# A change to a kernel

A Trainium2 kernel in raw Bass. Each change is traced through the code before it is run; then its result is given, and at the end why.

## The inputs

The reference program's inputs, by name, type and shape:

~~~text
x: float32 [1, 1024, 128]
ctx_1024: float32 [1, 6404, 128]
L0_attn_norm_w: float32 [128]
L0_attn_op_w: float32 [128, 128]
L0_attn_op_b: float32 [128]
L0_attn_f_in_w: float32 [514, 64]
L0_attn_f_conv_w: float32 [384, 4]
L0_attn_f_conv_b: float32 [384]
L0_attn_f_dt_bias: float32 [2]
L0_attn_f_A_log: float32 [2]
L0_attn_f_D: float32 [2]
L0_attn_f_gnorm_w: float32 [128]
L0_attn_f_outp_w: float32 [64, 128]
L0_attn_b_in_w: float32 [514, 64]
L0_attn_b_conv_w: float32 [384, 4]
L0_attn_b_conv_b: float32 [384]
L0_attn_b_dt_bias: float32 [2]
L0_attn_b_A_log: float32 [2]
L0_attn_b_D: float32 [2]
L0_attn_b_gnorm_w: float32 [128]
L0_attn_b_outp_w: float32 [64, 128]
L0_xattn_gamma_media: float32 [128]
L0_xattn_beta_media: float32 [128]
L0_xattn_gamma_lat: float32 [128]
L0_xattn_beta_lat: float32 [128]
L0_xattn_Wq: float32 [128, 1024]
L0_xattn_bq: float32 [1024]
L0_xattn_Wkv: float32 [128, 2048]
L0_xattn_bkv: float32 [2048]
L0_xattn_Wo: float32 [1024, 128]
L0_xattn_bo: float32 [128]
L0_ffn_ln_gamma: float32 [128]
L0_ffn_ln_beta: float32 [128]
L0_ffn_router_w: float32 [128, 8]
L0_ffn_gate_up_w: float32 [8, 128, 1024]
L0_ffn_down_w: float32 [8, 512, 128]
L0_ffn_shared_gate_up_w: float32 [128, 256]
L0_ffn_shared_down_w: float32 [128, 128]
~~~

## The kernel

This version passes the check below. Parts that the changes do not touch are left out, as marked.

~~~python
import numpy as np
from contextlib import ExitStack
import concourse.bass as bass
from concourse import mybir
F32, F16, U32 = mybir.dt.float32, mybir.dt.float16, mybir.dt.uint32
ACT, ALU, AX = mybir.ActivationFunctionType, mybir.AluOpType, mybir.AxisListType
P = 128
D = 128
T = 1024
TC = T // P
CTX = 6404
CC = CTX // P
LEFT = CTX - CC * P
HD = 64
H = 8
E, F, FS = 8, 512, 128
EPS = 1e-5
NCH = 1 + TC + CC
LAT0, CTX0 = 1, 1 + TC
QB = 512
NBLK = H * T // QB
# ... lines 22 to 24 left out
XS, WS, HS = 16.0, 64.0, 4.0
# ... lines 26 to 36 left out
RING = 4
UPS = DOWNS = 3
DOWN0 = 2 + UPS
NPART = 6
HT = TC // 2
# ... lines 42 to 67 stand in the diff
    def __init__(self, i, k):
        self.i, self.k = i, k
def step_number(j, st):
    return NS * j + 6 * st.i + (LOOP0 + st.k) if isinstance(st, Turn) else NS * j + st
def place_of(st):
    return (LOOP0 + st.k, st.i) if isinstance(st, Turn) else (st, 0)
# ... lines 74 to 78 left out
def layer(nc, a, out):
    ctx = ExitStack()
    with ctx:
# ... lines 82 to 84 left out
        def sem(name):
            sems[name] = ctx.enter_context(nc.semaphore(name))
            return sems[name]
        def carve(arena):
            at = [0]
            def take(shape, dt=F32, p=P):
                n = int(np.prod(shape))
                words = n if dt != F16 else (n + 1) // 2
                v = arena[0:p, at[0]:at[0] + words]
                at[0] += words
                assert at[0] <= arena.shape[1], (at[0], arena.shape)
                if dt != F32:
                    v = v.bitcast(dt)
                if len(shape) > 1:
                    names = "abcde"[:len(shape)]
                    v = v.rearrange(f"p ({' '.join(names)}) -> p {' '.join(names)}",
                                    **{k: s for k, s in zip(names, shape)})
                return v
            return take
        PS = ctx.enter_context(nc.psum_tensor("PS", [P, 8, 512], F32))
        z_arena = sb("z_arena", [P, 4 * NCH * P // 2])
        take = carve(z_arena)
        Zhi, Zlo = take([NCH, P], F16), take([NCH, P], F16)
        ZThi, ZTlo = take([NCH * P], F16), take([NCH * P], F16)
        take = carve(z_arena)
# ... lines 110 to 112 left out
        take = carve(z_arena)
        xfT_1 = take([QB])
        xfhi_1, xflo_1 = take([QB], F16), take([QB], F16)
        hhi, hlo = take([2, 4, QB], F16), take([2, 4, QB], F16)
        shi, slo = take([QB], F16), take([QB], F16)
        gcl, sil, hid = take([RING, QB]), take([RING, QB]), take([RING, QB])
        xf_1 = take([HT, D])
        p_arena = sb("p_arena", [P, CC * P])
        take = carve(p_arena)
        ctx_sb = take([CC, P])
        take = carve(p_arena)
# ... lines 124 to 129 stand in the diff
        Wkv, Wo = take([2 * H * D]), take([H, D])
        take = carve(a_arena)
        A = take([4, 4, QB], F16)
        w_arena = sb("w_arena", [P, 15744])
        take = carve(w_arena)
        GUhi, GUlo = take([E, 2 * F], F16), take([E, 2 * F], F16)
        DNhi, DNlo = take([E, 4, D], F16), take([E, 4, D], F16)
# ... lines 137 to 139 left out
        take = carve(w_arena)
# ... lines 141 to 158 left out
        take = carve(ah_arena)
        AHhi, AHlo = take([H, 2, D], F16), take([H, 2, D], F16)
        take = carve(ah_arena)
        xs2 = take([TC, 2, 2, HD])
        VO = sb("VO", [P, H, 2, D + 2])
        wt_arena = sb("wt_arena", [P, 2 * 5 * P])
        take = carve(wt_arena)
# ... lines 166 to 169 left out
        take = carve(wt_arena)
        WT = take([2, 5 * P])
        take = carve(wt_arena)
        xfhi_0, xflo_0 = take([QB], F16), take([QB], F16)
        lg, cb, cb2 = take([2, HT, E]), take([2, HT, E]), take([2, HT, E])
        mx8, ix8, ixf = take([2, HT, 8]), take([2, HT, 8], U32), take([2, HT, 8])
        ex, wts = take([2, HT]), take([2, 2, HT])
        yi, ui = take([2 * HT], U32), take([2 * HT])
        AH32 = sb("AH32", [P, 2, D])
        acc = sb("acc", [P, TC, D])
        m_arena = sb("m_arena", [P, T])
        take = carve(m_arena)
        Bm, Xw = take([2, 2, P]), take([2, 2, P])
        take = carve(m_arena)
        zl = take([TC, D])
        take = carve(m_arena)
        xf_0, xfT_0 = take([HT, D]), take([QB])
        xf, xfT, xfhi, xflo = (xf_0, xf_1), (xfT_0, xfT_1), (xfhi_0, xfhi_1), (xflo_0, xflo_1)
        R0, R00 = sb("R0", [1, 2, QB]), sb("R00", [1, 2, QB])
        I32, J32, ones, Epat = (sb(n, [P, P]) for n in ("I32", "J32", "ones", "Epat"))
        I16, J16 = sb("I16", [P, P], F16), sb("J16", [P, P], F16)
# ... lines 191 to 204 left out
        iota8 = sb("iota8", [P, E])
        rw = sb("rw", [P, E])
        rt = sb("rt", [P, 6, TC])
        V = {n: vecs[:, i:i + 1] for i, n in enumerate(
# ... lines 209 to 214 left out
        consts = sem("consts")
# ... lines 216 to 226 left out
        diag_ready, ss_ps, yo_used = sem("diag_ready"), sem("ss_ps"), sem("yo_used")
# ... lines 228 to 234 left out
        a_ps, a_hi, a_lo, r0_done = sem("a_ps"), sem("a_hi"), sem("a_lo"), sem("r0_done")
        mx_done, mx_read, m_col, m_neg, m_row = sem("mx_done"), sem("mx_read"), sem("m_col"), sem("m_neg"), sem("m_row")
        row_sum, row_hi, row_lo = sem("row_sum"), sem("row_hi"), sem("row_lo")
        qk_done, hi_ready, p32_ready, lo_ready = sem("qk_done"), sem("hi_ready"), sem("p32_ready"), sem("lo_ready")
        pv_done, u_evac, o_ps, o_rd, o_acc = sem("pv_done"), sem("u_evac"), sem("o_ps"), sem("o_rd"), sem("o_acc")
        w_scaled, w_head = sem("w_scaled"), sem("w_head")
# ... lines 241 to 247 stand in the diff
        def heads_of(v):
            return v.rearrange("p (h d) -> p h d", h=2)
        def doubled(v):
            return heads_of(v).unsqueeze(2).to_broadcast([P, 2, 2, HD])
# ... lines 252 to 261 left out
        for q, m in enumerate(dirs):
            lo, hi = HD * q, HD * q + HD
# ... lines 264 to 296 left out
        def halves_of(bank, at=0):
# ... lines 298 to 314 left out
        def row_bank(b):
            return 4 if isinstance(b, int) and b == 0 else 6
        def left_columns(zt):
# ... lines 318 to 323 stand in the diff
            for hi, lo in (dst[0:2], dst[2:4]):
                if len(hi.shape) == 3:
                    hi, lo = (x.rearrange("p i d -> p (i d)") for x in (hi, lo))
                for o in range(0, hi.shape[1], piece):
                    w = min(piece, hi.shape[1] - o)
# ... lines 329 to 331 left out
        def _(sp):
# ... lines 333 to 336 left out
            for s_part, part in zip(ld_ctx, ct):
                sp.dma_start(*part).then_inc(s_part, 16)
            loads(sp, ld_mw, mw)
            loads(sp, ld_aw, aw)
            sp.dma_start(Wq, a["Wq"]).then_inc(ld_b, 16)
# ... lines 342 to 347 stand in the diff
            sp.wait_ge(zlT_v, 2)
            sp.wait_ge(z_lo, N_HI + 1)
            for e in range(E + 1):
                if e >= 2:
                    sp.wait_ge(stage_used, NPART * (e - 1))
                b = stage[:, e % 2]
                if e < E:
                    sp.dma_start(b[:, 0:2 * F], a["gate_up_w"][e]).then_inc(ld_st[e % 2], 16)
                    sp.dma_start(b[:, 2 * F:].rearrange("p (i d) -> p i d", i=4),
                                 a["down_w"][e].rearrange("(i p) d -> p i d", p=P)).then_inc(ld_st[e % 2], 16)
# ... lines 358 to 363 stand in the diff
            sp.wait_ge(stored, 16 * TC)
        @block.gpsimd
        def _(pool):
            g = nc.gpsimd
            n = [0]
            def settle(ins):
                n[0] += 1
                ins.then_inc(pool_step, 1)
                pool.wait_ge(pool_step, n[0])
# ... lines 373 to 375 left out
            g.affine_select(out=J32[:], in_=J32[:], compare_op=ALU.not_equal, fill=1.0, base=1 - P,
                            pattern=[[1, P]], channel_multiplier=1)
            settle(g.affine_select(out=I32[:], in_=I32[:], compare_op=ALU.not_equal, fill=1.0, base=0,
                                   pattern=[[-1, P]], channel_multiplier=1))
# ... lines 380 to 465 left out
            for e in range(E + 1):
                pool.wait_ge(ld_st[e % 2], 32 * (e // 2) + 32)
                pairs = (GUhi[:, e], GUlo[:, e], DNhi[:, e], DNlo[:, e]) if e < E else (SGhi, SGlo, SDhi, SDlo)
                for k, (src, hi, lo) in enumerate(stage_parts(e % 2, pairs)):
                    n_piece = NPART * e + k + 1
                    g.tensor_scalar(src, src, WS, 0.0, ALU.mult, ALU.add).then_inc(w_scaled, 1)
                    pool.wait_ge(w_scaled, n_piece)
                    g.tensor_copy(hi, src).then_inc(w_head, 1)
                    pool.wait_ge(w_head, n_piece)
                    g.tensor_tensor(lo, src, hi, ALU.subtract).then_inc(stage_used, 1)
# ... lines 476 to 491 stand in the diff
            def root(k):
                act.wait_ge(sq_in, k)
# ... lines 494 to 591 left out
            def wide_act(h):
# ... lines 593 to 595 left out
                s.copy(WT[:, h % 2, 0:3 * P], PS[:, W_BANKS(h)[0], 0:3 * P]).then_inc(wt_sb, 1)
                act.wait_ge(wt_ps, 2 * h + 2)
                s.copy(WT[:, h % 2, 3 * P:5 * P], PS[:, W_BANKS(h)[1], 0:2 * P]).then_inc(wt_sb, 1)
            def joint_act(h):
                act.wait_ge(ah_ps, h + 1)
                b = PS[:, W_BANKS(h)[2], :].rearrange("p (k g d) -> p k g d", k=2, g=2)
# ... lines 602 to 607 stand in the diff
            def turned_keys(i, dst, done):
                c0, w = (KV_GROUPS + [(0, 1)])[i]
                bank = high_bank(i) if dst is ZThi else low_bank(i)
                act.wait_ge(zt_ps, (0 if dst is ZThi else N_KEYS) + i + 1)
                if c0:
                    s.copy(dst[:, c0 * P:(c0 + w) * P], PS[:, bank, 0:w * P]).then_inc(done, 1)
# ... lines 614 to 710 left out
            def silu(u, k):
                act.wait_ge(f_clip, u + 1)
                if not (isinstance(u, int) and u < RING):
                    act.wait_ge(f_hid, u + (1 - RING))
                s.activation(sil[:, k % RING], gcl[:, k % RING], ACT.Silu, scale=1 / (XS * WS)).then_inc(f_silu, 1)
            def high(u, k, dst, freed):
# ... lines 717 to 754 stand in the diff
            v = nc.vector
            n = [0]
            def settle(ins):
                n[0] += 1
                ins.then_inc(dve_step, 1)
                dve.wait_ge(dve_step, n[0])
            def inv_root(k, w, var, mul=1.0, add=EPS, twice=False):
                first = v.tensor_scalar(rs[:, 0, 0:w], var, mul, add, ALU.mult, ALU.add)
                if twice:
                    first = v.tensor_scalar(rs[:, 0, w:2 * w], var, 1.0 + EPS, EPS * EPS, ALU.mult, ALU.add)
# ... lines 765 to 914 left out
            for c in range(TC):
# ... lines 916 to 935 left out
                elif c == 4:
                    dve.wait_ge(ld_mw, N_MW)
                    v.scalar_tensor_tensor(out=x_sb, in0=x_sb, scalar=2.0, in1=opb[:].unsqueeze(1).to_broadcast([P, TC, D]),
                                           op0=ALU.mult, op1=ALU.add)
                elif c == 5:
                    dve.wait_ge(ld_aw, N_AW)
                    for g, k in enumerate("ml"):
# ... lines 943 to 948 stand in the diff
            dve.wait_ge(out_evac, TC)
            dve.wait_ge(z_scaled, CC + 1)
            v.memset(zl[:, :, 0:1], ZS)
            dve.wait_ge(ss_ps, 1)
# ... lines 953 to 1075 left out
            def turned_low(half):
                dve.wait_ge(xf_hi, half + 1)
                v.scalar_tensor_tensor(out=xflo[half], in0=xfT[half], scalar=XS, in1=xfhi[half], op0=ALU.mult,
                                       op1=ALU.subtract).then_inc(xf_lo, 1)
            def route(half, piece):
                m, l = mx8[:, half], lg[:, half]
                wide = lambda x: x.unsqueeze(2).to_broadcast([P, HT, E])
                if piece == 0:
                    for t in range(HT):
                        last = v.max(m[:, t], l[:, t])
                    settle(last)
                elif piece == 1:
                    for t in range(HT):
                        last = v.max_index(ix8[:, half, t], m[:, t], l[:, t])
                    settle(last)
                elif piece == 2:
                    v.tensor_copy(ixf[:, half], ix8[:, half])
                    v.tensor_tensor(ex[:, half].unsqueeze(2), m[:, :, 1:2], m[:, :, 0:1], ALU.subtract).then_inc(rt_v, 1)
                elif piece == 3:
                    dve.wait_ge(rt_a, half + 1)
                    settle(v.tensor_scalar(wts[:, half, 0], ex[:, half], 1.0, HS * WS, ALU.add, ALU.mult))
                    settle(v.reciprocal(wts[:, half, 0], wts[:, half, 0]))
                    settle(v.tensor_tensor(wts[:, half, 1], wts[:, half, 0], ex[:, half], ALU.mult))
                elif piece < 6:
                    k, dst = piece - 4, (cb, cb2)[piece - 4][:, half]
                    settle(v.tensor_tensor(dst, iota8[:].unsqueeze(1).to_broadcast([P, HT, E]),
                                           ixf[:, half, :, k:k + 1].to_broadcast([P, HT, E]), ALU.is_equal))
                    settle(v.tensor_tensor(dst, dst, wide(wts[:, half, k]), ALU.mult))
                else:
                    settle(v.tensor_tensor(cb[:, half], cb[:, half], cb2[:, half], ALU.add))
# ... lines 1106 to 1179 left out
            project_acc(NBLK - 1, 0)
            project_acc(NBLK - 1, 1)
            def clip(u, k):
                dve.wait_ge(f_gate, u + 1)
                if not (isinstance(u, int) and u < RING):
# ... lines 1185 to 1282 stand in the diff
                last = v.bn_aggr(mv[:, t, :], st6[:, t, :])
            settle(last)
            inv_root(4, HT, mv[:, 0:HT, 1])
            for t in ALL_TILES:
                norm_row(xf[1][:, t, :], acc[:, HT + t, :], t).then_inc(fin, 1)
        @block.tensor
        def _(pe):
            t = nc.tensor
            def mm(o, l, r, start=True, stop=True):
                return t.matmul(o, l, r, start=start, stop=stop)
# ... lines 1293 to 1679 left out
            def turned_low(i):
                c0, w = (KV_GROUPS + [(0, 1)])[i]
                pe.wait_ge(z_lo, (c0 - CTX0 + w - 1) // HIW + 2 if c0 else 1)
                if i >= 1:
                    pe.wait_ge(zt_lo, i if low_bank(i) == low_bank(i - 1) else i - 1)
                turned_keys(i, Zlo, low_bank(i))
# ... lines 1686 to 1731 left out
            def gate_up(u, k, hi, lo, at, o, half):
                if o == 0 and u >= 2:
                    pe.wait_ge(f_clip, u - 1)
                if o == 1 and u >= UPS:
                    pe.wait_ge(f_hid, u + 1 - UPS)
                xh, xl = xfhi[half], xflo[half]
                bank, c = PS[:, 2 + u % UPS if o else u % 2], slice(at, at + P)
                mm(bank, hi[:, c], xh, stop=False)
                mm(bank, hi[:, c], xl, start=False, stop=False)
                mm(bank, lo[:, c], xh, start=False).then_inc((f_gate, f_up)[o], 1)
            def down(n, ready, hid_hi, hid_lo, his, los):
                pe.wait_ge(f_lo, ready)
                if n >= DOWNS:
                    pe.wait_ge(dn_acc, n + 1 - DOWNS)
                o = PS[:, DOWN0 + n % DOWNS, 0:P]
                for i in range(len(his)):
                    mm(o, hid_hi[i], his[i], start=i == 0, stop=False)
# ... lines 1749 to 1784 stand in the diff
                    pe.wait_ge(xf_lo, 2)
                else:
                    pe.wait_ge(stage_used, NPART * E + 2)
                for o in range(2):
# ... lines 1789 to 1818 stand in the diff
    "L0_xattn_beta_lat": "beta_lat", "L0_xattn_Wq": "Wq", "L0_xattn_bq": "bq", "L0_xattn_Wkv": "Wkv",
# ... lines 1820 to 1824 left out
def kernel(**inputs):
# ... lines 1826 to 1830 left out
    def dram(name):
        x = _np.ascontiguousarray(inputs[name])
        arrays[f"in_{name}"] = x
        return nc.dram_tensor(f"in_{name}", x.shape, mybir.dt.from_np(x.dtype), kind="ExternalInput").ap()
# ... lines 1835 to 1840 left out
~~~

## The check

Each version is built for the chip and then run in the instruction-level simulator with its race detector on. The run must end, and the outputs must be finite and agree with the reference within bounds. A version can fail by a data race, a semaphore race, a deadlock, NaN or inf, wrong values, a read of memory that it has not written, or a refusal by the build. The simulator fills memory that was never written with NaN and refuses most reads of bytes that still belong to an earlier tile.

## Change 1, to the kernel above

~~~diff
--- before.py
+++ after.py
@@ -42,26 +42,33 @@
 UNITS = 1 + 4 * E
 def unit_of(half, e, i):
     return UNITS * half + 1 + 4 * e + i
-def tile_of(half, e, t):
-    if half:
-        return 42 + 4 * e + t
-    return 4 + 4 * e + t if isinstance(e, int) and e == 0 else 9 + t if isinstance(e, int) and e == 1 else 6 + 4 * e + t
+def tile_of(e, t):
+    if isinstance(e, int) and e < 4:
+        return (4, 9, 14, 19)[e] + t
+    return 25 + 4 * (e - 4) + t
 def shared_tile(half, t):
-    return 38 * half + t
-TURNED, ROUTED = 8, 13
-NTILES = tile_of(1, E - 1, HT - 1) + 1
+    return 41 * half + t
+TURNED, ROUTED, COUNTED, ROWS = 8, 13, 18, (23, 24)
+NTILES = shared_tile(1, HT - 1) + 1
 ALL_TILES = range(HT)
-def tiles_at(half, e, i):
+SLOTS = 15
+ROW = 2 * D + 4
+def tiles_at(e, i):
     plain = {0: ([("own", -2, 2)], [("own", -2, 3)]), 1: ([], []), 2: ([], [("own", -1, 0)]), 3: ([], [("own", -1, 1)])}
-    first = {(0, 0): {0: ([], []), 2: ([("shared", 0, 0)], [("shared", 0, 1)]), 3: ([("shared", 0, 2)], [("shared", 0, 3)])},
-             (0, 1): {0: ([], [])},
-             (0, 2): {1: ([], [("turned", 0, 0)])},
-             (0, 3): {1: ([], [("routed", 0, 0)])},
-             (1, 0): {0: ([], []), 1: ([], [("other", E - 1, 0)]), 2: ([], [("other", E - 1, 1)]),
-                      3: ([("other", E - 1, 2)], [("other", E - 1, 3)])},
-             (1, 1): {0: ([("shared", 0, 0)], [("shared", 0, 1)]), 1: ([("shared", 0, 2)], [("shared", 0, 3)])}}
-    return first.get((half, e) if isinstance(e, int) else None, {}).get(i, plain[i])
+    first = {0: {0: ([], []), 2: ([("shared", 0, 0)], [("shared", 0, 1)]), 3: ([("shared", 0, 2)], [("shared", 0, 3)])},
+             1: {0: ([], [])},
+             2: {1: ([], [("turned", 0, 0)])},
+             3: {1: ([], [("routed", 0, 0)])},
+             4: {1: ([], [("counted", 0, 0)])},
+             5: {1: ([("rows", 0, 0)], [("rows", 1, 0)])}}
+    return first.get(e, {}).get(i, plain[i])
 BEFORE_SHARED = ([("other", E - 2, 2)], [("other", E - 2, 3)])
+BEHIND_SHARED = {0: ([("other", E - 1, 0)], [("other", E - 1, 1)]), 1: ([("other", E - 1, 2)], [("other", E - 1, 3)]),
+                 2: ([("shared", 0, 0), ("shared", 0, 1)], [("shared", 0, 2), ("shared", 0, 3)])}
+def unit_of_slots(i):
+    return UNITS + 1 + i
+def up_bank(u):
+    return 2 + u % UPS if u <= UNITS else 2 + (u + 1) % 2
 def is_latent(chunk):
     return LAT0 <= chunk < CTX0
 class Turn:
@@ -124,6 +131,19 @@
         Phi, Plo = take([3, 2 * QB], F16), take([3, 2 * QB], F16)
         P32 = take([2, 2 * QB])
         U_sb = take([2, QB])
+        take = carve(p_arena)
+        xrow = take([2, HT, ROW], F16)
+        xg_sb = take([SLOTS, ROW], F16)
+        xt, yw = take([3, 2, P], F16), take([3, 2, P], F16)
+        Cs, slot_iota, zrow = take([3, QB], F16), take([QB], F16), take([P], F16)
+        tokid, oh, cnt = take([HT]), take([2, HT, E]), take([HT, E])
+        rk, pf, place_in, pr = take([2, HT, E]), take([HT, E]), take([HT, E]), take([2, HT, E])
+        posf, posu = take([2, HT]), take([2, HT], U32)
+        ntu, ntf, incl, begin = take([E], U32), take([E]), take([E]), take([E])
+        reach, etf, etu = take([SLOTS, E]), take([SLOTS]), take([SLOTS], U32)
+        xrow_f = xrow.rearrange('p k t n -> p (k t n)').bitcast(F32).rearrange('p (k t n) -> p k t n', k=2, t=HT)
+        xg_f = xg_sb.rearrange('p i n -> p (i n)').bitcast(F32).rearrange('p (i n) -> p i n', i=SLOTS)
+        xg_dram = nc.dram_tensor("xg_dram", (SLOTS * P, ROW // 2), F32, kind="Internal").ap()
         a_arena = sb("a_arena", [P, 4 * 4 * QB // 2])
         take = carve(a_arena)
         zs_b = take([TC, P])
@@ -241,7 +261,12 @@
         xf_ready, xfT_ps, xfT_v, xf_hi, xf_lo = sem("xf_ready"), sem("xfT_ps"), sem("xfT_v"), sem("xf_hi"), sem("xf_lo")
         rt_ps, rt_read, rt_v, rt_a = sem("rt_ps"), sem("rt_read"), sem("rt_v"), sem("rt_a")
         f_gate, f_up, f_clip, f_silu, f_hid, f_hi, f_lo = (sem(n) for n in ("f_gate", "f_up", "f_clip", "f_silu", "f_hid", "f_hi", "f_lo"))
-        dn_ps, dn_acc, last_lo = sem("dn_ps"), sem("dn_acc"), sem("last_lo")
+        dn_ps, dn_acc = sem("dn_ps"), sem("dn_acc")
+        xg_zero, strict_ready, slot_consts = sem("xg_zero"), sem("strict_ready"), sem("slot_consts")
+        cnt_ready, et_ready, rows_ready = sem("cnt_ready"), sem("et_ready"), sem("rows_ready")
+        sent = sem("sent")
+        xg_ld = [sem(f"xg_ld{k}") for k in range(3)]
+        xt_ps, xt_sb, c_ready, y_ps, y_hi, y_lo, comb_ps = (sem(n) for n in ("xt_ps", "xt_sb", "c_ready", "y_ps", "y_hi", "y_lo", "comb_ps"))
         acc_ready = sem("acc_ready")
         fin, stored, sq_st = sem("fin"), sem("stored"), sem("sq_st")
         block = ctx.enter_context(nc.Block())
@@ -318,6 +343,10 @@
             return zt[:, 0:96].rearrange("p (g n) -> p g n", n=32)[:, :, 0:LEFT]
         def W_BANKS(h):
             return (4, 5, 6 + h % 2) if h < EARLY else (6, 7, 5)
+        SLOT_PARTS = [range(0, 3), range(3, 9), range(9, SLOTS)]
+        hh_hi, hh_lo = (h.rearrange("p a i n -> p (a i) n") for h in (hhi, hlo))
+        def part_of(i):
+            return [i in r for r in SLOT_PARTS].index(True)
         def stage_parts(par, dst):
             piece = 256
             at = 0
@@ -342,6 +371,9 @@
             sp.dma_start(brow[0:1, :], bcast_row(a["bq"], 1)).then_inc(ld_b, 16)
             sp.dma_start(brow[1:3, :], a["bkv"].rearrange("(r n) -> r n", r=2)).then_inc(ld_b, 16)
             loads(sp, ld_fv, fv)
+            sp.wait_ge(consts, 2)
+            sp.dma_start(xg_dram.rearrange("(p i) n -> p (i n)", p=P),
+                         VO[:].rearrange("p h g n -> p (h g n)")[:, 0:SLOTS * ROW // 2]).then_inc(xg_zero, 16)
             sp.wait_ge(z_lo, 1)
             sp.dma_start(Zhi[32:32 + LEFT, 0, :], Zlo[0:LEFT, 0, :]).then_inc(left_st, 16)
             sp.dma_start(Zhi[64:64 + LEFT, 0, :], Zhi[0:LEFT, 0, :]).then_inc(left_st, 16)
@@ -358,6 +390,10 @@
                 else:
                     sp.dma_start(b[:, 0:2 * FS], a["shared_gate_up_w"]).then_inc(ld_st[e % 2], 16)
                     sp.dma_start(b[:, 2 * FS:2 * FS + D], a["shared_down_w"]).then_inc(ld_st[e % 2], 16)
+            sp.wait_ge(sent, 16 * 2 * HT)
+            for k, r in enumerate(SLOT_PARTS):
+                sp.dma_start(xg_f[:, r.start:r.stop, :],
+                             xg_dram.rearrange("(i p) n -> p i n", p=P)[:, r.start:r.stop, :]).then_inc(xg_ld[k], 16)
             for c in range(TC):
                 sp.wait_ge(fin, c + 1)
                 sp.dma_start(outr[:, c, :], xf[c // HT][:, c % HT, :]).then_inc(stored, 16)
@@ -476,16 +512,34 @@
             def hidden_low(u, k, lo, hi):
                 pool.wait_ge(f_hi, u + 1)
                 g.tensor_tensor(lo, hid[:, k % RING], hi, ALU.subtract).then_inc(f_lo, 1)
-            def expert_low(half, e, par, blocks=4):
-                for i in range(blocks):
-                    hidden_low(unit_of(half, e, i), half + 1 + i, hlo[:, par, i], hhi[:, par, i])
-            for half in range(2):
-                hidden_low(UNITS * half, half, slo, shi)
-                with pool.Fori(0, E // 2 - half) as pair:
-                    for par in range(2):
-                        expert_low(half, 2 * pair + par, par)
-            for e in (E - 2, E - 1):
-                expert_low(1, e, e % 2, 4 if e < E - 1 else 3)
+            pool.wait_ge(ss_ps, 1)
+            g.affine_select(out=J32[:], in_=ones[:], compare_op=ALU.is_gt, fill=0.0, base=0,
+                            pattern=[[1, P]], channel_multiplier=-1).then_inc(strict_ready, 1)
+            pool.wait_ge(o_acc, 2 * NBLK)
+            g.iota(slot_iota, [[1, QB]], base=0, channel_multiplier=0, allow_small_or_imprecise_dtypes=True)
+            g.iota(tokid, [[P, HT]], base=0, channel_multiplier=1, allow_small_or_imprecise_dtypes=True)
+            g.memset(zrow, 0.0).then_inc(slot_consts, 1)
+            def expert_low(e, par, send=()):
+                for i in range(4):
+                    hidden_low(unit_of(0, e, i), 1 + i, hlo[:, par, i], hhi[:, par, i])
+                    if i < len(send):
+                        send_rows(*send[i])
+            def send_rows(k, t):
+                if (k, t) == (0, 0):
+                    pool.wait_ge(rows_ready, 1)
+                    pool.wait_ge(xg_zero, 16)
+                g.indirect_dma_start(xg_dram, bass.IndirectOffsetOnAxis(ap=posu[:, k, t:t + 1], axis=0), xrow_f[:, k, t, :],
+                                     None).then_inc(sent, 16)
+            hidden_low(0, 0, slo, shi)
+            with pool.Fori(0, 3) as pair:
+                for par in range(2):
+                    expert_low(2 * pair + par, par)
+            for e in (6, 7):
+                expert_low(e, e % 2, [(e - 6, t) for t in range(HT)])
+            hidden_low(UNITS, 1, slo, shi)
+            for i in range(SLOTS):
+                u = unit_of_slots(i)
+                hidden_low(u, u, hh_lo[:, i % 8], hh_hi[:, i % 8])
         @block.scalar
         def _(act):
             s = nc.scalar
@@ -602,6 +656,8 @@
                 scale = AHS * AS / ZS * float(D) ** -0.5
                 if h:
                     act.wait_ge(ah_lo, h)
+                else:
+                    act.wait_ge(xg_zero, 16)
                 s.activation(AH32[:], b[:, 0], ACT.Copy, scale=scale).then_inc(ah_f32, 1)
                 s.activation(AHhi[:, h], b[:, 0], ACT.Copy, scale=scale).then_inc(ah_sb, 1)
                 s.copy(VO[:, h, :, 0:D], b[:, 1]).then_inc(ah_sb, 1)
@@ -717,38 +773,52 @@
                 act.wait_ge(f_hid, u + 1)
                 after(act, dn_ps, freed)
                 s.copy(dst, hid[:, k % RING]).then_inc(f_hi, 1)
-            def expert_high(half, e, par, i):
-                static = isinstance(e, int)
-                if static and e < 2:
-                    freed = tile_of(0, E - 2 + e, HT - 1) + 1 if half else 0
-                else:
-                    freed = tile_of(half, e - 2, HT - 1) + 1
-                high(unit_of(half, e, i), half + 1 + i, hhi[:, par, i], freed)
-            def shared_act(half):
-                silu(UNITS * half, half)
-                if half:
-                    expert_high(0, E - 1, 1, 3)
-            def expert_act(half, e, par):
+            def expert_high(e, par, i):
+                freed = 0 if isinstance(e, int) and e < 2 else tile_of(e - 2, HT - 1) + 1
+                high(unit_of(0, e, i), 1 + i, hhi[:, par, i], freed)
+            def expert_act(e, par):
                 for i in range(4):
-                    silu(unit_of(half, e, i), half + 1 + i)
+                    silu(unit_of(0, e, i), 1 + i)
                     if i:
-                        expert_high(half, e, par, i - 1)
-                    elif isinstance(e, int) and e == 0:
-                        high(UNITS * half, half, shi, shared_tile(0, HT - 1) + 1 if half else 0)
+                        expert_high(e, par, i - 1)
+                    elif e == 0:
+                        high(0, 0, shi, 0)
                     else:
-                        expert_high(half, e - 1, 1 - par, 3)
-                    if half == 0 and isinstance(e, int) and (e, i) == (2, 3):
+                        expert_high(e - 1, 1 - par, 3)
+                    if (e, i) == (2, 3):
                         half_act(1, 0)
-                    if half == 0 and isinstance(e, int) and (e, i) == (4, 2):
+                    if (e, i) == (4, 2):
                         half_act(1, 1)
                         s.activation(rt[:, 5, 0:1], iota8[:, 0:1], ACT.Silu)
-            shared_act(0)
+            def slots_turned(i):
+                act.wait_ge(xt_ps, i + 1)
+                if i >= 3:
+                    act.wait_ge(f_up, unit_of_slots(i - 3) + 1)
+                s.copy(xt[:, i % 3], PS[:, 4, i % 2 * 2 * P:(i % 2 + 1) * 2 * P].rearrange("p (k n) -> p k n", k=2)).then_inc(xt_sb, 1)
+            def weighed_high(i):
+                act.wait_ge(y_ps, i + 1)
+                if i >= 3:
+                    act.wait_ge(comb_ps, i - 2)
+                s.activation(yw[:, i % 3, 0], PS[:, 5, i % 4 * P:(i % 4 + 1) * P], ACT.Copy,
+                             scale=xg_f[:, i, D + 1:D + 2]).then_inc(y_hi, 1)
+            silu(0, 0)
             for e in range(E):
-                expert_act(0, e, e % 2)
-            shared_act(1)
-            for e in range(E):
-                expert_act(1, e, e % 2)
-            expert_high(1, E - 1, 1, 3)
+                expert_act(e, e % 2)
+            silu(UNITS, 1)
+            expert_high(E - 1, 1, 3)
+            slots_turned(0)
+            high(UNITS, 1, shi, shared_tile(0, HT - 1) + 1)
+            for i in range(SLOTS + 3):
+                if i + 1 < SLOTS:
+                    slots_turned(i + 1)
+                if i < SLOTS:
+                    silu(unit_of_slots(i), unit_of_slots(i))
+                if i >= 3:
+                    weighed_high(i - 3)
+                if i < SLOTS:
+                    if i >= 8:
+                        act.wait_ge(y_ps, i - 7)
+                    high(unit_of_slots(i), unit_of_slots(i), hh_hi[:, i % 8], tile_of(E - 2 + i // 4, HT - 1) + 1 if i < 8 else 0)
             root(4)
         @block.vector
         def _(dve):
@@ -943,6 +1013,7 @@
                         settle(v.tensor_scalar(Tm[:, g], Epat[:], V["g_" + k], None, ALU.mult))
                         v.tensor_copy(Tm[:, g, 0:1], V["b_" + k]).then_inc(t_ready, 1)
                 elif c == 6:
+                    dve.wait_ge(xg_zero, 16)
                     for h in range(H):
                         last = v.tensor_copy(VO[:, h, :, D:D + 1], I32[:, 0:1].unsqueeze(1).to_broadcast([P, 2, 1]))
                     last.then_inc(t_ready, 1)
@@ -1185,98 +1256,162 @@
                     dve.wait_ge(f_silu, u + (1 - RING))
                 lim = 10.0 * XS * WS
                 v.tensor_scalar(gcl[:, k % RING], PS[:, u % 2], lim, -lim, ALU.min, ALU.max).then_inc(f_clip, 1)
-            def hidden(u, k):
+            def hidden(u, k, bank=None):
                 dve.wait_ge(f_silu, u + 1)
                 dve.wait_ge(f_up, u + 1)
                 if not (isinstance(u, int) and u < RING):
                     dve.wait_ge(f_hi, u + (1 - RING))
                     dve.wait_ge(f_lo, u + (1 - RING))
-                v.scalar_tensor_tensor(out=hid[:, k % RING], in0=PS[:, 2 + u % UPS], scalar=HS / (XS * WS),
+                v.scalar_tensor_tensor(out=hid[:, k % RING], in0=PS[:, 2 + u % UPS if bank is None else bank], scalar=HS / (XS * WS),
                                        in1=sil[:, k % RING], op0=ALU.mult, op1=ALU.mult).then_inc(f_hid, 1)
-            def down_acc(n, c, share, bank=None):
+            def down_acc(n, c, share):
                 dve.wait_ge(dn_ps, n + 1)
                 if n >= 2:
                     dve.wait_ge(dn_acc, n - 1)
-                bank = DOWN0 + n % DOWNS if bank is None else bank
-                v.scalar_tensor_tensor(out=acc[:, c, :], in0=PS[:, bank, 0:P], scalar=share,
+                v.scalar_tensor_tensor(out=acc[:, c, :], in0=PS[:, DOWN0 + n % DOWNS, 0:P], scalar=share,
                                        in1=acc[:, c, :], op0=ALU.mult, op1=ALU.add).then_inc(dn_acc, 1)
-            def expert_acc(half, e, t, bank=None):
-                down_acc(tile_of(half, e, t), HT * half + t, cb[:, half, t, e:e + 1], bank)
+            def expert_acc(e, t):
+                down_acc(tile_of(e, t), t, cb[:, 0, t, e:e + 1])
+            def bank_of(n):
+                return PS[:, DOWN0 + n % DOWNS]
+            def tile_read(n):
+                dve.wait_ge(dn_acc, n)
+                v.memset(ui[:, 0:1], 0.0).then_inc(dn_acc, 1)
             def tile_dve(half, e, kind, k, t):
                 if kind == "own":
-                    expert_acc(half, e + k, t)
+                    expert_acc(e + k, t)
                 elif kind == "other":
-                    expert_acc(0, k, t)
+                    expert_acc(k, t)
                 elif kind == "shared":
                     down_acc(shared_tile(half, t), HT * half + t, 1 / (HS * WS))
                 elif kind == "turned":
                     dve.wait_ge(dn_ps, TURNED + 1)
                     turned(1, DOWN0 + TURNED % DOWNS).then_inc(xfT_v, 1)
                     dve.wait_ge(xfT_v, 2)
-                    dve.wait_ge(dn_acc, TURNED)
-                    v.memset(ui[:, 0:1], 0.0).then_inc(dn_acc, 1)
+                    tile_read(TURNED)
+                elif kind == "routed":
+                    dve.wait_ge(dn_ps, ROUTED + 1)
+                    v.tensor_copy(lg[:, 1], bank_of(ROUTED)[:, 0:HT * E].rearrange("p (c e) -> p c e", c=HT)).then_inc(rt_read, 1)
+                    dve.wait_ge(rt_read, 2)
+                    tile_read(ROUTED)
+                elif kind == "counted":
+                    dve.wait_ge(dn_ps, COUNTED + 1)
+                    settle(v.tensor_copy(rk.rearrange("p a t e -> p (a t e)"), bank_of(COUNTED)[:, 0:2 * HT * E]))
+                    tile_read(COUNTED)
                 else:
-                    dve.wait_ge(dn_ps, ROUTED + 1)
-                    v.tensor_copy(lg[:, 1], PS[:, DOWN0 + ROUTED % DOWNS, 0:HT * E].rearrange("p (c e) -> p c e", c=HT)).then_inc(rt_read, 1)
-                    dve.wait_ge(rt_read, 2)
-                    dve.wait_ge(dn_acc, ROUTED)
-                    v.memset(ui[:, 0:1], 0.0).then_inc(dn_acc, 1)
-            def side_work(half, e, i):
+                    dve.wait_ge(dn_ps, ROWS[k] + 1)
+                    settle(v.tensor_copy(xrow[:, :, :, k * D:(k + 1) * D],
+                                         bank_of(ROWS[k]).rearrange("p (t n) -> p t n", t=HT).unsqueeze(1).to_broadcast([P, 2, HT, D])))
+                    tile_read(ROWS[k])
+            def hot(piece):
+                if piece == 0:
+                    for k in range(2):
+                        last = v.tensor_tensor(oh[:, k], iota8[:].unsqueeze(1).to_broadcast([P, HT, E]),
+                                               ixf[:, 1, :, k:k + 1].to_broadcast([P, HT, E]), ALU.is_equal)
+                    settle(last)
+                    v.tensor_tensor(cnt, oh[:, 0], oh[:, 1], ALU.add).then_inc(cnt_ready, 1)
+                elif piece == 1:
+                    settle(v.tensor_copy(pf[:, 0], rk[:, 1, 0]))
+                    for t in range(1, HT):
+                        settle(v.tensor_tensor(pf[:, t], pf[:, t - 1], rk[:, 1, t], ALU.add))
+                elif piece == 2:
+                    settle(v.tensor_scalar(ntu, pf[:, HT - 1], float(P - 1), None, ALU.add))
+                    settle(v.tensor_scalar(ntu, ntu, 7, None, ALU.logical_shift_right))
+                    settle(v.tensor_copy(ntf, ntu))
+                    settle(v.tensor_tensor_scan(incl, ones[:, 0:E], ntf, 0.0, ALU.mult, ALU.add))
+                elif piece == 3:
+                    settle(v.tensor_tensor(begin, incl, ntf, ALU.subtract))
+                    settle(v.tensor_scalar(begin, begin, float(P), None, ALU.mult))
+                    settle(v.tensor_tensor(place_in, rk[:, 0], begin.unsqueeze(1).to_broadcast([P, HT, E]), ALU.add))
+                    settle(v.tensor_tensor(place_in[:, 1:HT], place_in[:, 1:HT], pf[:, 0:HT - 1], ALU.add))
+                elif piece == 4:
+                    settle(v.tensor_tensor(pr, oh, place_in.unsqueeze(1).to_broadcast([P, 2, HT, E]), ALU.mult))
+                    settle(v.tensor_reduce(posf.unsqueeze(3), pr, AX.X, ALU.add))
+                    settle(v.tensor_copy(posu, posf))
+                elif piece == 5:
+                    dve.wait_ge(slot_consts, 1)
+                    v.tensor_copy(xrow_f[:, :, :, D], tokid.unsqueeze(1).to_broadcast([P, 2, HT]))
+                    v.tensor_copy(xrow_f[:, :, :, D + 1], wts[:, 1]).then_inc(rows_ready, 1)
+                else:
+                    settle(v.tensor_tensor(reach[0:1], incl[0:1].unsqueeze(1).to_broadcast([1, SLOTS, E]),
+                                           slot_iota[0:1, 0:SLOTS].unsqueeze(2).to_broadcast([1, SLOTS, E]), ALU.is_le))
+                    settle(v.tensor_reduce(etf[0:1].unsqueeze(2), reach[0:1], AX.X, ALU.add))
+                    v.tensor_scalar(etu[0:1], etf[0:1], float(E - 1), None, ALU.min).then_inc(et_ready, 1)
+            def side_work(e, i):
                 at = 4 * e + i
-                if half == 0:
-                    if at == 0:
-                        dve.wait_ge(o_acc, 2 * NBLK)
-                    if at < 8:
-                        half_norm(1, at)
-                    elif at == 12:
-                        turned_low(1)
-                    elif at in (13, 14):
-                        half_norm(1, at - 5)
-                    elif 15 <= at < 18:
-                        route(1, at - 15)
-                    elif 21 <= at < 25:
-                        route(1, at - 18)
-                elif 5 <= at < 13:
-                    if at == 5:
+                if at == 0:
+                    dve.wait_ge(o_acc, 2 * NBLK)
+                if at < 8:
+                    half_norm(1, at)
+                elif at == 12:
+                    turned_low(1)
+                elif at in (13, 14):
+                    half_norm(1, at - 5)
+                elif at == 15:
+                    route(1, 0)
+                    route(1, 1)
+                elif at == 16:
+                    route(1, 2)
+                    settle(v.memset(ui[:, 0:1], 0.0))
+                    hot(0)
+                elif at in (18, 19, 20):
+                    hot(at - 17)
+                elif at == 21:
+                    hot(4)
+                    route(1, 3)
+                elif at == 22:
+                    hot(5)
+                elif at == 24:
+                    hot(6)
+            def expert_dve(e):
+                for i in range(4):
+                    clip(unit_of(0, e, i), 1 + i)
+                    if i:
+                        tiles, of = tiles_at(e, i - 1), e
+                    elif e == 0:
+                        tiles, of = ([], []), e
+                    else:
+                        tiles, of = tiles_at(e - 1, 3), e - 1
+                    for kind, k, t in sum(tiles, []):
+                        tile_dve(0, of, kind, k, t)
+                    hidden(unit_of(0, e, i) - 1, i)
+                    side_work(e, i)
+            def choice(i):
+                dve.wait_ge(xg_ld[part_of(i)], 16)
+                if i >= 3:
+                    dve.wait_ge(comb_ps, i - 2)
+                v.tensor_scalar(Cs[:, i % 3], slot_iota, xg_f[:, i, D:D + 1], None, ALU.is_equal).then_inc(c_ready, 1)
+            def weighed_low(i):
+                dve.wait_ge(y_hi, i + 1)
+                v.scalar_tensor_tensor(out=yw[:, i % 3, 1], in0=PS[:, 5, i % 4 * P:(i % 4 + 1) * P], scalar=xg_f[:, i, D + 1:D + 2],
+                                       in1=yw[:, i % 3, 0], op0=ALU.mult, op1=ALU.subtract).then_inc(y_lo, 1)
+            clip(0, 0)
+            for e in range(E):
+                expert_dve(e)
+            clip(UNITS, 1)
+            hidden(UNITS - 1, UNITS - 1)
+            for kind, k, t in sum(tiles_at(E - 1, 3), []) + sum(BEFORE_SHARED, []):
+                tile_dve(0, E - 1, kind, k, t)
+            hidden(UNITS, UNITS)
+            for i in range(SLOTS):
+                u = unit_of_slots(i)
+                clip(u, u)
+                choice(i)
+                if i >= 3:
+                    weighed_low(i - 3)
+                for kind, k, t in sum(BEHIND_SHARED.get(i, ()), []):
+                    tile_dve(1, E, kind, k, t)
+                hidden(u, u, up_bank(u))
+                if 4 <= i < 12:
+                    if i == 4:
                         dve.wait_ge(dn_acc, shared_tile(1, 0))
-                    half_norm(0, at - 5, twice=False)
-            def shared_dve(half):
-                clip(UNITS * half, half)
-                if half:
-                    hidden(UNITS * half - 1, half + 3)
-                    for kind, k, t in sum(tiles_at(0, E - 1, 3), []):
-                        tile_dve(0, E - 1, kind, k, t)
-            def expert_dve(half, e, par):
-                static = isinstance(e, int)
-                for i in range(4):
-                    clip(unit_of(half, e, i), half + 1 + i)
-                    if i:
-                        tiles, of = tiles_at(half, e, i - 1), (half, e)
-                    elif static and e == 0:
-                        tiles, of = BEFORE_SHARED if half else ([], []), (half, e)
-                    else:
-                        tiles, of = tiles_at(half, e - 1, 3), (half, e - 1)
-                    for kind, k, t in sum(tiles, []):
-                        tile_dve(*of, kind, k, t)
-                    hidden(unit_of(half, e, i) - 1, half + i)
-                    if static:
-                        side_work(half, e, i)
-            shared_dve(0)
-            for e in range(E):
-                expert_dve(0, e, e % 2)
-            shared_dve(1)
-            for e in range(E):
-                expert_dve(1, e, e % 2)
-            hidden(unit_of(1, E - 1, 3), 1 + 1 + 3)
-            for kind, k, t in sum(tiles_at(1, E - 1, 3), []):
-                tile_dve(1, E - 1, kind, k, t)
-            dve.wait_ge(f_hi, unit_of(1, E - 1, 3) + 1)
-            v.tensor_tensor(hlo[:, 1, 3], hid[:, (1 + 1 + 3) % RING], hhi[:, 1, 3], ALU.subtract).then_inc(last_lo, 1)
-            for t in (2, 3):
-                expert_acc(1, E - 2, t)
+                    half_norm(0, i - 4, twice=False)
+            for i in range(SLOTS - 3, SLOTS):
+                weighed_low(i)
+            dve.wait_ge(comb_ps, SLOTS)
+            dve.wait_ge(dn_acc, NTILES)
             for t in ALL_TILES:
-                expert_acc(1, E - 1, t, DOWN0 + tile_of(1, E - 1, 0) % DOWNS if t == 0 else (0, 2, 3)[t - 1])
-                dve.wait_ge(dn_acc, tile_of(1, E - 1, t) + 1)
+                settle(v.tensor_tensor(acc[:, HT + t, :], acc[:, HT + t, :], PS[:, 7, t * P:(t + 1) * P], ALU.add))
                 v.bn_stats(st6[:, t, :], acc[:, HT + t, :]).then_inc(sq_st, 1)
             dve.wait_ge(sq_st, HT)
             for t in ALL_TILES:
@@ -1749,36 +1884,43 @@
                     mm(o, hid_hi[i], los[i], start=False, stop=False)
                     last = mm(o, hid_lo[i], his[i], start=False, stop=i == len(his) - 1)
                 last.then_inc(dn_ps, 1)
-            def last_bank(t):
-                return DOWN0 + tile_of(1, E - 1, 0) % DOWNS if t == 0 else (0, 2, 3)[t - 1]
-            def last_downs(t, blocks):
+            def expert_down(e, par, t):
                 at = slice(t * P, (t + 1) * P)
-                o = PS[:, last_bank(t), 0:P]
-                for i in blocks:
-                    h, l = hhi[:, 1, i, at], hlo[:, 1, i, at]
-                    mm(o, h, DNhi[:, E - 1, i, :], start=i == 0, stop=False)
-                    mm(o, h, DNlo[:, E - 1, i, :], start=False, stop=False)
-                    last = mm(o, l, DNhi[:, E - 1, i, :], start=False, stop=i == 3)
-                return last
-            def expert_down(half, e, par, t):
-                at = slice(t * P, (t + 1) * P)
-                down(tile_of(half, e, t), unit_of(half, e, 3) + 1,
+                down(tile_of(e, t), unit_of(0, e, 3) + 1,
                      [hhi[:, par, i, at] for i in range(4)], [hlo[:, par, i, at] for i in range(4)],
                      [DNhi[:, e, i, :] for i in range(4)], [DNlo[:, e, i, :] for i in range(4)])
-            def tile_pe(half, e, par, kind, k, t):
+            def tile_pe(half, e, kind, k, t):
                 if kind == "own":
-                    expert_down(half, e + k, (par + k) % 2, t)
+                    expert_down(e + k, (e + k) % 2, t)
                 elif kind == "other":
-                    expert_down(0, k, k % 2, t)
+                    expert_down(k, k % 2, t)
                 elif kind == "shared":
                     at = slice(t * P, (t + 1) * P)
                     down(shared_tile(half, t), UNITS * half + 1, [shi[:, at]], [slo[:, at]], [SDhi], [SDlo])
                 elif kind == "turned":
                     pe.wait_ge(dn_acc, TURNED + 1 - DOWNS)
                     half_turned(1, DOWN0 + TURNED % DOWNS).then_inc(dn_ps, 1)
-                else:
+                elif kind == "routed":
                     pe.wait_ge(dn_acc, ROUTED + 1 - DOWNS)
                     half_routed(1, DOWN0 + ROUTED % DOWNS).then_inc(dn_ps, 1)
+                elif kind == "counted":
+                    pe.wait_ge(dn_acc, COUNTED + 1 - DOWNS)
+                    pe.wait_ge(cnt_ready, 1)
+                    pe.wait_ge(strict_ready, 1)
+                    o = PS[:, DOWN0 + COUNTED % DOWNS]
+                    of_all = cnt.rearrange("p t e -> p (t e)")
+                    mm(o[:, 0:HT * E], J32[:], of_all)
+                    mm(o[:, HT * E:2 * HT * E], ones[:], of_all).then_inc(dn_ps, 1)
+                else:
+                    pe.wait_ge(dn_acc, ROWS[k] + 1 - DOWNS)
+                    if k == 0:
+                        pe.wait_ge(xf_hi, 2)
+                        pe.wait_ge(xf_lo, 2)
+                    o = PS[:, DOWN0 + ROWS[k] % DOWNS]
+                    for t_ in range(HT):
+                        at = slice(t_ * P, (t_ + 1) * P)
+                        last = mm(o[:, at], (xfhi, xflo)[k][1][:, at], I16[:])
+                    last.then_inc(dn_ps, 1)
             def shared_pe(half):
                 if half:
                     pe.wait_ge(xf_hi, 2)
@@ -1789,30 +1931,85 @@
                     gate_up(UNITS * half, half, SGhi, SGlo, FS * o, o, half)
                     if half:
                         for kind, k, t_ in BEFORE_SHARED[o]:
-                            tile_pe(0, E, 0, kind, k, t_)
-            def expert_pe(half, e, par):
+                            tile_pe(0, E, kind, k, t_)
+            def expert_pe(e):
                 for i in range(4):
                     for o in range(2):
-                        gate_up(unit_of(half, e, i), half + 1 + i, GUhi[:, e], GUlo[:, e], i * P + F * o, o, half)
-                        for kind, k, t_ in tiles_at(half, e, i)[o]:
-                            tile_pe(half, e, par, kind, k, t_)
+                        gate_up(unit_of(0, e, i), 1 + i, GUhi[:, e], GUlo[:, e], i * P + F * o, o, 0)
+                        for kind, k, t_ in tiles_at(e, i)[o]:
+                            tile_pe(0, e, kind, k, t_)
+            GU_flat = [w.rearrange("p e c -> p (e c)") for w in (GUhi, GUlo)]
+            DN_flat = [w.rearrange("p e i d -> p (e i d)") for w in (DNhi, DNlo)]
+            def turn_slots(i):
+                pe.wait_ge(xg_ld[part_of(i)], 16)
+                if i == 0:
+                    pe.wait_ge(f_hid, UNITS)
+                elif i >= 2:
+                    pe.wait_ge(xt_sb, i - 1)
+                for k in range(2):
+                    at = (i % 2 * 2 + k) * P
+                    last = mm(PS[:, 4, at:at + P], xg_sb[:, i, k * D:(k + 1) * D], I16[:])
+                last.then_inc(xt_ps, 1)
+            def slots_gate_up(i, o):
+                u = unit_of_slots(i)
+                if o == 0:
+                    pe.wait_ge(xt_sb, i + 1)
+                    pe.wait_ge(f_clip, u - 1)
+                else:
+                    pe.wait_ge(f_hid, u - 2 if i == 0 else u - 1)
+                bank = PS[:, up_bank(u) if o else u % 2]
+                xh, xl = xt[:, i % 3, 0], xt[:, i % 3, 1]
+                for blk in range(4):
+                    hi, lo = (w[:, bass.ds(expert[i] * (2 * F) + (F * o + blk * P), P)] for w in GU_flat)
+                    c = bank[:, blk * P:(blk + 1) * P]
+                    mm(c, hi, xh, stop=False)
+                    mm(c, hi, xl, start=False, stop=False)
+                    last = mm(c, lo, xh, start=False)
+                last.then_inc((f_gate, f_up)[o], 1)
+            def slots_down(i):
+                u = unit_of_slots(i)
+                pe.wait_ge(f_lo, u + 1)
+                if i == 0:
+                    pe.wait_ge(dn_acc, NTILES)
+                elif i >= 4:
+                    pe.wait_ge(y_lo, i - 3)
+                o = PS[:, 5, i % 4 * P:(i % 4 + 1) * P]
+                for blk in range(4):
+                    at = slice(blk * P, (blk + 1) * P)
+                    hi, lo = (w[:, bass.ds(expert[i] * (4 * D) + blk * D, D)] for w in DN_flat)
+                    mm(o, hh_hi[:, i % 8, at], hi, start=blk == 0, stop=False)
+                    mm(o, hh_hi[:, i % 8, at], lo, start=False, stop=False)
+                    last = mm(o, hh_lo[:, i % 8, at], hi, start=False, stop=blk == 3)
+                last.then_inc(y_ps, 1)
+            def combine(i):
+                pe.wait_ge(c_ready, i + 1)
+                pe.wait_ge(y_lo, i + 1)
+                if i == 0:
+                    mm(PS[:, 7, :], zrow[0:1, :], slot_iota[0:1, :], stop=False)
+                for t_ in range(HT):
+                    at = slice(t_ * P, (t_ + 1) * P)
+                    for k in range(2):
+                        last = mm(PS[:, 7, at], Cs[:, i % 3, at], yw[:, i % 3, k], start=False, stop=i == SLOTS - 1 and k == 1)
+                last.then_inc(comb_ps, 1)
             shared_pe(0)
             for e in range(E):
-                expert_pe(0, e, e % 2)
+                expert_pe(e)
             shared_pe(1)
-            for e in range(E):
-                expert_pe(1, e, e % 2)
-            for t_ in (2, 3):
-                expert_down(1, E - 2, 0, t_)
-            pe.wait_ge(f_lo, unit_of(1, E - 1, 2) + 1)
-            pe.wait_ge(f_clip, unit_of(1, E - 1, 2) + 1)
-            pe.wait_ge(f_hid, unit_of(1, E - 1, 2) + 1)
-            pe.wait_ge(dn_acc, tile_of(1, E - 1, 0) + 1 - DOWNS)
-            for t_ in range(HT):
-                last_downs(t_, range(3))
-            pe.wait_ge(last_lo, 1)
-            for t_ in range(HT):
-                last_downs(t_, range(3, 4)).then_inc(dn_ps, 1)
+            pe.wait_ge(et_ready, 1)
+            expert = [t.value_load(etu[0:1, i:i + 1], min_val=0, max_val=E - 1) for i in range(SLOTS)]
+            turn_slots(0)
+            for i in range(SLOTS + 3):
+                if i + 1 < SLOTS:
+                    turn_slots(i + 1)
+                for o in range(2):
+                    if i < SLOTS:
+                        slots_gate_up(i, o)
+                    for kind, k, t_ in BEHIND_SHARED.get(i, ((), ()))[o]:
+                        tile_pe(1, E, kind, k, t_)
+                if 2 <= i < SLOTS + 2:
+                    slots_down(i - 2)
+                if i >= 3:
+                    combine(i - 3)
 _NAMES = {
     "x": "x", "ctx_1024": "ctx", "L0_attn_norm_w": "norm_w", "L0_attn_op_w": "op_w", "L0_attn_op_b": "op_b",
     "L0_xattn_gamma_media": "gamma_media", "L0_xattn_beta_media": "beta_media", "L0_xattn_gamma_lat": "gamma_lat",
~~~

### Trace

1. The diff, hunk by hunk.
 - Numbering: `tile_of(e, t)`, `shared_tile`, `COUNTED`, `ROWS`, `SLOTS = 15`, `ROW = 260`, `BEHIND_SHARED`, `unit_of_slots`, `up_bank`.
 - `p_arena` gets a new carve from `xrow` to `etu`. DRAM gets `xg_dram`.
 - Semaphores: `last_lo` goes; `xg_zero`, `strict_ready`, `slot_consts`, `cnt_ready`, `et_ready`, `rows_ready`, `sent`, `xg_ld`, `xt_ps`, `xt_sb`, `c_ready`, `y_ps`, `y_hi`, `y_lo` and `comb_ps` come.
 - Helpers `SLOT_PARTS`, `hh_hi`/`hh_lo`, `part_of`.
 - SP: writes zeros from `VO` to `xg_dram`; loads `xg_f` after `sent`.
 - Pool: rewrites `J32`, makes iotas, scatters rows, runs `hidden_low` for slots.
 - ACT: waits on `xg_zero`; `slots_turned` (bank 4), `weighed_high` (bank 5).
 - DVE: `hot`, `choice`, `weighed_low`, the slot loop, a final add from bank 7.
 - PE: counting and row matmuls, `turn_slots`, `slots_gate_up`, `slots_down`, `combine`.

2. Do the tile numbers follow the PE's order? e=0 issues shared tiles 0 to 3. e=1 issues 4, 5. e=2 issues 6, 7, turned 8, 9, 10. e=3 issues 11, 12, routed 13, 14, 15. e=4 issues 16, 17, counted 18, 19, 20. e=5 issues 21, 22, rows 23 and 24, then 25, 26. e=7 ends with 33, 34; `BEFORE_SHARED` is 35, 36; `BEHIND_SHARED` is 37 to 40, then shared 41 to 44. `tile_of(7, 0)` = 25 + 12 = 37 and `shared_tile(1, 0)` = 41. The numbers agree, and `NTILES` is 45.

3. Space in `p_arena` (6400 words): 1040 + 1950 + 384 + 384 + 768 + 256 + 64 = 4846, and the small tiles bring it to about 5336. It fits. Are the old readers of `P32` and `Phi` done? `pool.wait_ge(o_acc, 2 * NBLK)` precedes Pool's writes. The DVE issues the last projections before its own, and `rows_ready` and `sent` carry that order on to SP's load.

4. Zero fill: the source is `VO[...][:, 0:SLOTS * ROW // 2]`, 1950 of 2080 words. Whether `VO` is wholly zero at `consts` 2 lies in lines left out. Later writers of `VO` wait on `xg_zero` 16, in ACT at h=0 and in DVE at c=6. SP reaches this DMA after plain loads, so no cycle shows.

5. Routing: can 1024 rows need more than 15 tiles? Eight full tiles plus seven of padding make 15 at most. `J32` keeps ones where j - p > 0, so `mm(..., J32[:], of_all)` gives the count over earlier partitions. `pf` accumulates tile totals, `begin` = 128 × (incl - ntf), and `place_in` adds all three. `reach` counts experts with incl ≤ i, clamped to 7. Destinations are unique inside each scatter. The Trainium skill warns that repeated indices in one indirect scatter lose writes; none repeat here. Padding rows carry weight 0.

6. Scatter order: `rows_ready` is raised at e=5, i=2, after the DVE has handled tiles 23 and 24 and `posu` was settled at step 21. Pool waits for it and for `xg_zero` before the first send. SP waits for `sent` 128, the full total of eight DMAs. This order holds.

7. Entering the slot phase: unit 32 used up bank 4, and `turn_slots(0)` waits `f_hid` 33, which is that unit's read. Slot 0 is u=34: gate bank 0 after `f_clip` 33, up bank 3 after `f_hid` 32 (unit 31 was bank 3). Slot 1 is u=35: up bank 2 after `f_hid` 34 (unit 33 was bank 2). Slot 2 is u=36: bank 3 after `f_hid` 35. The handoffs hold.

8. Slots 0 to 2 on the DVE. It runs `clip(34)`, `choice(0)`, tiles 37 to 40, `hidden(34)` and so on. `choice` has no ring wait for i < 3, so `c_ready` reaches 3. In trip 2 the four shared tiles bring `dn_acc` to 45, which frees `slots_down(0)` on the PE. `y_ps` becomes 1.

9. Slot 3 on the DVE. The lines are, in order:
 - `clip(u, u)`, with u=37;
 - `choice(i)`, which for i=3 executes `dve.wait_ge(comb_ps, i - 2)`, that is `comb_ps` ≥ 1;
 - `if i >= 3: weighed_low(i - 3)`, that is `weighed_low(0)`.
 Who raises `comb_ps`? Only `combine`, by `last.then_inc(comb_ps, 1)`. What does `combine(0)` need? `pe.wait_ge(c_ready, 1)`, which is met, and `pe.wait_ge(y_lo, i + 1)`, that is `y_lo` ≥ 1. Who raises `y_lo`? Only `weighed_low`, whose first call on the DVE queue stands behind the wait in `choice(3)`.

10. Could another path break this circle? The PE in trip 3 runs `slots_gate_up(3, 0)`, `slots_gate_up(3, 1)`, `slots_down(1)`, then `combine(0)`. None of these raises `y_lo`. ACT in trip 3 runs `weighed_high(0)`, which raises `y_hi` only. The drain loop with `weighed_low` for slots 12 to 14 comes later on the DVE. The DVE stream is strictly in order and its waits block what follows. So DVE waits for `comb_ps` 1, PE waits for `y_lo` 1, and neither can move. The three-deep `Cs` ring makes choice 3 reuse slot 0, so the wait is a true buffer dependency placed before the work it depends on.

11. Remaining places. `yw` has the same depth: `weighed_high(3)` waits `comb_ps` 1, at ACT trip 6; that alone is no circle. In bank 5 the PE may write slot 1's columns while ACT or DVE reads slot 0's, and in bank 4 `turn_slots(1)` writes while ACT copies half 0. The skill says accesses of one bank and quadrant by two engines collide even at disjoint columns. Whether these overlap in time depends on the schedule. The logical shift by `7` on a uint32 tile looks legal, and `ntu` stays exact. The last add from bank 7 would sit behind `comb_ps` 15, which is never reached.

12. Weighing. The circle `choice(3)` → `comb_ps` → `combine(0)` → `y_lo` → `weighed_low(0)` → behind `choice(3)` is certain on every schedule and data set. The bank sharing of step 11 could be met slightly earlier if the detector counts disjoint columns of a bank as a conflict, but it is only possible. The unseen state of `VO` is also only possible. The forecast is a run that stops in the slot phase, with DVE and PE waiting on each other.

Verdict before the run: it deadlocks (chance of passing: 3 in 100).

### Result

The version failed with a data race.

~~~text
PsumBankConflict: PSUM bank conflict (core 0): Activation READ(PS) and the earlier PE WRITE(PS) both use PSUM bank 4, partitions 0-31, and nothing orders them: the earlier instruction is PE instruction #8103 and engine Activation is only synchronized with PE instructions through #8101.
Prior Instruction I-9523 :  PE Matmult out=[dt.float32@PS_set+2432:[[4096, 128], [1, 128]]] in=[dt.float16@I16_set:[[128, 128], [1, 128]], dt.float16@p_arena_set+2468:[[12800, 128], [1, 128]]] start_tensor_calc=True stop_tensor_calc=True tile_size=(128, 128) tile_position=(0, 0)  update:S[xt_ps]++1
Current Instruction I-1865 : ACT TensorCopy wait:S[xt_ps]>=1 out=[dt.float16@p_arena_set+5980:[[12800, 128], [1, 256]]] in=[dt.float32@PS_set+2048:[[4096, 128], [1, 256]]]  update:S[xt_sb]++1
~~~

## Trying a fix

Step 11 found it: PE #8103, writing `PS_set+2432`, is `turn_slots(1)`, k=1; ACT, reading `PS_set+2048`, is `slots_turned(0)`, ordered only through #8101. Bank 4 needs one owner at a time. Bank 5 has the same slip; free bank 6 lets slots alternate. Step 9's circle needs `weighed_low` first.

~~~diff
--- before.py
+++ after.py
@@ -800,5 +800,5 @@
                 if i >= 3:
                     act.wait_ge(comb_ps, i - 2)
-                s.activation(yw[:, i % 3, 0], PS[:, 5, i % 4 * P:(i % 4 + 1) * P], ACT.Copy,
+                s.activation(yw[:, i % 3, 0], PS[:, 5 + i % 2, 0:P], ACT.Copy,
                              scale=xg_f[:, i, D + 1:D + 2]).then_inc(y_hi, 1)
             silu(0, 0)
@@ -1384,5 +1384,5 @@
             def weighed_low(i):
                 dve.wait_ge(y_hi, i + 1)
-                v.scalar_tensor_tensor(out=yw[:, i % 3, 1], in0=PS[:, 5, i % 4 * P:(i % 4 + 1) * P], scalar=xg_f[:, i, D + 1:D + 2],
+                v.scalar_tensor_tensor(out=yw[:, i % 3, 1], in0=PS[:, 5 + i % 2, 0:P], scalar=xg_f[:, i, D + 1:D + 2],
                                        in1=yw[:, i % 3, 0], op0=ALU.mult, op1=ALU.subtract).then_inc(y_lo, 1)
             clip(0, 0)
@@ -1397,7 +1397,7 @@
                 u = unit_of_slots(i)
                 clip(u, u)
-                choice(i)
                 if i >= 3:
                     weighed_low(i - 3)
+                choice(i)
                 for kind, k, t in sum(BEHIND_SHARED.get(i, ()), []):
                     tile_dve(1, E, kind, k, t)
@@ -1945,6 +1945,6 @@
                 if i == 0:
                     pe.wait_ge(f_hid, UNITS)
-                elif i >= 2:
-                    pe.wait_ge(xt_sb, i - 1)
+                else:
+                    pe.wait_ge(xt_sb, i)
                 for k in range(2):
                     at = (i % 2 * 2 + k) * P
@@ -1972,7 +1972,7 @@
                 if i == 0:
                     pe.wait_ge(dn_acc, NTILES)
-                elif i >= 4:
-                    pe.wait_ge(y_lo, i - 3)
-                o = PS[:, 5, i % 4 * P:(i % 4 + 1) * P]
+                elif i >= 2:
+                    pe.wait_ge(y_lo, i - 1)
+                o = PS[:, 5 + i % 2, 0:P]
                 for blk in range(4):
                     at = slice(blk * P, (blk + 1) * P)
~~~

`turn_slots(i)` now waits for the copy of slot i - 1, which `slots_gate_up(i - 1, 0)` needs anyway. Each y bank is rewritten after `y_lo` i - 1, already required by `combine(i - 2)`; bank 6 is free at `dn_acc` 45. `weighed_low` before `choice` opens the circle, because `combine(i - 3)` needs nothing later on the DVE. The slot arithmetic has never run to its end, so wrong values or another hidden race remain the risk. Chance of passing: 80 in 100.

The patched version stopped with an error in the simulator.

~~~text
RuntimeError: I-12602: start=False matmul into PS outside an open accumulation group in that PSUM bank (none started, already stopped, or the data belongs to another group): missing start=True?
~~~

### A second try, on top of the first

The run shows no sign of the bank 4 conflict or the circle; another fault that they hid now shows. The message refuses I-12602, a `start=False` matmul into a bank whose group is not open. Among the printed slot lines only `combine` carries one group across calls. The zero matmul opens it over all of bank 7, but at i = 14 the term `stop=i == SLOTS - 1 and k == 1` stops it at `t_` = 0, and `t_` = 1 then comes with `start=False`. The distance from I-9523, `turn_slots(1)`, is 3079 over fifteen slots, which likely places I-12602 at the end rather than at the first `combine`. The repair has to stop the group once, after the last product. A zero matmul over the whole bank closes exactly what the first one opened.

~~~diff
--- before.py
+++ after.py
@@ -1990,5 +1990,7 @@
                     at = slice(t_ * P, (t_ + 1) * P)
                     for k in range(2):
-                        last = mm(PS[:, 7, at], Cs[:, i % 3, at], yw[:, i % 3, k], start=False, stop=i == SLOTS - 1 and k == 1)
+                        last = mm(PS[:, 7, at], Cs[:, i % 3, at], yw[:, i % 3, k], start=False, stop=False)
+                if i == SLOTS - 1:
+                    last = mm(PS[:, 7, :], zrow[0:1, :], slot_iota[0:1, :], start=False)
                 last.then_inc(comb_ps, 1)
             shared_pe(0)
~~~

Every product of `combine` now falls inside one group, and only the closing matmul stops it. That matmul adds exact zeros, so the sums stay, and it raises the fifteenth `comb_ps`, so the count is unchanged and the DVE reads bank 7 after the stop. No wait or space is added. What remains is the final add, the last norm and the comparison with the reference, none of which has yet been reached. Chance of passing: 86 in 100.

The patched version passed the check.

The run confirms that both refusals are gone and the outputs agree; it was not run on a chip. As a whole the patch cures the race and opens the circle, though no run tested the bank 5, bank 6 and `choice` hunks alone. It gives up the overlap of `turn_slots(i)` with the copy of slot i - 1, and y's four places become two. The closing zero matmul changes no sum and serves only the simulator's bookkeeping of the group.

## Why change 1 failed

The rule for the race comes from the Trainium skill, "PSUM — Partial Sum Buffer": two engines must not touch one bank and quadrant at once, disjoint columns included. Before the change, the reuse of a bank waited for its last reader, as `gate_up` does with `f_clip` and `f_hid`.

The rule for the second fault is the simulator's: for this kernel's `combine`, a `start=False` matmul needs a group that is open in its bank, and one stop ends the group for every column. On trn2 the same page gives the stop flag no observable effect, so this fault alone would not change a chip's sums.

A chip would be exposed to the race: the page reports `PSUM_COLLISION`, with colliding reads mostly wrong, whenever the two accesses overlap in time. How often they would is not run.

The trace in hindsight. Step 11 had the pair but left it as "depends on the schedule", and step 12 ranked it as only possible, below the circle. Step 11 asked for overlap in time and step 12 for a detector that counts disjoint columns, while the message asks only that the two accesses to one bank be ordered. No wait orders the pair, and it stands at slot 0, while the circle closes at slot 3; `elif i >= 2` against the matmuls of i=1 would have shown both. Step 7 checked only `turn_slots(0)` for bank 4 and closed with "The handoffs hold".

Step 8 is wrong in a detail: `BEHIND_SHARED[0]` gives only tiles 37 and 38 before `hidden(34)`, and 39 and 40 come in trip 1. Step 10 leaves out `turn_slots(4)`, which opens the PE's trip 3. Neither slip changes the circle.

The circle of steps 9 and 10 follows from the printed code, but no run reached it: the first stopped earlier, and the first try, which also removed the race, opened it by putting `weighed_low` before `choice`. The patched version keeps that order.

No step looked at the `stop` term in `combine`, which is true for each `t_` at the last slot. Step 11 came to bank 7 only for the last add.

To carry over. When a ring is made of column slices of one PSUM bank, check that every two accesses by different engines to the same quadrant of the bank are ordered, reads against reads and the second trip included. Rank an unordered pair by where it is first reached, not below a later deadlock because its overlap is a matter of timing. Where one group fills a bank over many matmuls, check that it is started once, with or before its first product, and, for the simulator, stopped only with or after its last.
